# A change to a kernel

A Trainium2 kernel in Tile. Each change is traced through the code before it is run; then its result is given, and at the end why.

## The inputs

From the reference program:

~~~python
kernel_name = 'mk_cond_resid_d2_seqx_r2_4a87ed'
_drawn_inputs = setup_inputs
def setup_inputs(seed: int=0):
    np.random.seed(seed)
    _w = jnp.asarray
    def _rec_inputs():
        import jax
        import jax.numpy as jnp
        _rk = jax.random.key(seed)
        x = -0.000125 + 0.9999 * jax.random.normal(jax.random.fold_in(_rk, 1), (4, 1024, 512), jnp.float32)
        _lenS = 1024 - jax.random.randint(jax.random.fold_in(_rk, 7), (4,), 0, max(1, 1024 // 4) + 1, jnp.int32)
        _lenS2 = 1024 - jax.random.randint(jax.random.fold_in(_rk, 8), (4,), 0, max(1, 1024 // 4) + 1, jnp.int32)
        cond_1024 = 0.00513981 + 1.0024 * jax.random.normal(jax.random.fold_in(_rk, 11), (4, 512), jnp.float32)
        return (x, cond_1024)
    x, cond_1024 = _rec_inputs()
    def _L0_cond_setup():
        import jax, jax.numpy as jnp
        import numpy as np
        IN_FEATURES = 512
        OUT_FEATURES = 512
        BATCH = 32
        SEQ = 512
        EPS = 1e-08
        key = jax.random.key(seed)
        k1, k2, k3 = jax.random.split(key, 3)
        Efou = jax.random.normal(k1, (BATCH, SEQ, IN_FEATURES), dtype=jnp.float32)
        y = jax.random.normal(k2, (BATCH, IN_FEATURES), dtype=jnp.float32)
        weight = jax.random.normal(k3, (IN_FEATURES, OUT_FEATURES), dtype=jnp.float32)
        return {'Efou': Efou, 'y': y, 'weight': weight}
    _L0_cond_all = _L0_cond_setup()
    _L0_cond_in = {k: v for k, v in _L0_cond_all.items() if k in ('weight',)}
    del _L0_cond_all
    def _L1_cond_setup():
        import jax, jax.numpy as jnp
        import numpy as np
        D, HS, HE, E, K = (512, 1024, 512, 8, 2)
        B, T = (4, 512)
        N_SHARED = 1
        key = jax.random.key(seed)
        ks = jax.random.split(key, 9)
        g = lambda k, shape, s: jax.random.normal(k, shape, jnp.float32) * s
        return {'x': g(ks[0], (B, T, D), 1.0), 't_emb': g(ks[1], (B, D), 1.0), 'router_W': g(ks[2], (2 * D, E), 0.01), 'router_bias': jnp.zeros((E,), jnp.float32), 'w1': g(ks[3], (D, HS), 0.02), 'w3': g(ks[4], (D, HS), 0.02), 'w2': g(ks[5], (HS, D), 0.02), 'W1e': g(ks[6], (E, D, HE), 0.02), 'W2e': g(ks[7], (E, HE, D), 0.02)}
    _L1_cond_all = _L1_cond_setup()
    _L1_cond_in = {k: v for k, v in _L1_cond_all.items() if k in ('router_W', 'router_bias', 'w1', 'w3', 'w2', 'W1e', 'W2e')}
    del _L1_cond_all
    return {'x': x, 'cond_1024': cond_1024, 'L0_cond_weight': _L0_cond_in['weight'], 'L1_cond_router_W': _L1_cond_in['router_W'], 'L1_cond_router_bias': _L1_cond_in['router_bias'], 'L1_cond_w1': _L1_cond_in['w1'], 'L1_cond_w3': _L1_cond_in['w3'], 'L1_cond_w2': _L1_cond_in['w2'], 'L1_cond_W1e': _L1_cond_in['W1e'], 'L1_cond_W2e': _L1_cond_in['W2e']}
def setup_inputs(seed=0):
    import zlib
    import numpy as np
    out = dict(_drawn_inputs(seed))
    spreads = {'L1_cond_router_bias': (0.0, 0.769)}
    factors = {'L1_cond_router_W': 19.985}
    for name, (base, spread) in spreads.items():
        noise = np.random.default_rng([zlib.crc32(name.encode()), seed]).standard_normal(out[name].shape)
        drawn = base * np.exp(spread * noise) if base else spread * noise
        out[name] = jnp.asarray(drawn.astype(out[name].dtype))
    for name, factor in factors.items():
        out[name] = (out[name] * factor).astype(out[name].dtype)
    return out
~~~

## The kernel

This version passes the check below. Parts that the changes do not touch are left out, as marked.

~~~python
import math
from contextlib import ExitStack
import concourse.bass as bass
import concourse.tile as tile
from concourse import mybir
from concourse._compat import with_exitstack
from concourse.bass import ds, ts
FP = mybir.dt.float32
I32 = mybir.dt.int32
U32 = mybir.dt.uint32
AF = mybir.ActivationFunctionType
ALU = mybir.AluOpType
AX = mybir.AxisListType
P = 128
Q = 32
TB = 512
GS = 256
EPS = 1e-8
DENOM_MIN = 1e-9
LOWEST = -3.0e38
TAIL = 2
WARM = 5
@with_exitstack
def kernel_body(
# ... lines 25 to 33 left out
    w2: bass.AP,
    w1e: bass.AP,
    w2e: bass.AP,
    out: bass.AP,
):
    nc = tc.nc
    B, S, D = x.shape
    HS = w1.shape[1]
    E, _, HE = w1e.shape
    N = B * S
    KC = D // P
    NB = N // TB
    NS = TB // P
    NT = N // P
    BPB = S // TB
    HSC = HS // P
    HC = HE // P
    SUB = GS // P
    SEGS = GS // Q
    SURE = 2 * N // GS
    NSLOT = SURE + E - 1
    ROWS = NSLOT * GS
    LINES = ROWS // Q
# ... lines 57 to 62 left out
    const = ctx.enter_context(tc.tile_pool(name="const", bufs=1))
    big_pool = ctx.enter_context(tc.tile_pool(name="big", bufs=1))
    keep = ctx.enter_context(tc.tile_pool(name="keep", bufs=1))
    shw = ctx.enter_context(tc.tile_pool(name="shw", bufs=1))
    dram = ctx.enter_context(tc.tile_pool(name="dram", bufs=1, space=bass.MemoryType.DRAM))
    ps_a = ctx.enter_context(tc.tile_pool(name="ps_a", bufs=4, space=bass.MemoryType.PSUM))
    ps_b = ctx.enter_context(tc.tile_pool(name="ps_b", bufs=1, space=bass.MemoryType.PSUM))
    def bank_a(name):
        return ps_a.tile([P, TB], FP, tag="a", name=name)
    turns = []
    def bank_b(name, n=None):
        if n is None:
            n = len(turns) % 4
            turns.append(name)
        return ps_b.tile([P, TB], FP, tag=f"b{n}", name=name)
    x1_d = dram.tile([N, D], FP, name="x1_d")
    ys_d = dram.tile([ROWS, D], FP, name="ys_d")
    base_d = dram.tile([early * TB, D], FP, name="base_d")
    w1e_d = dram.tile([E * P, KC * HE], FP, name="w1e_d")
    tok_d = dram.tile([ROWS, 1], I32, name="tok_d")
    x1_segs = x1_d.rearrange("n (g c) -> (n g) c", c=P)
    def rows_to_features(eng, tile_ap, dram_2d):
        v = dram_2d.rearrange("(g k j) o -> g j k o", g=KC, k=KC, j=Q)
        for g in range(KC):
            eng.dma_start(out=tile_ap[ts(g, Q)], in_=v[g])
    def load_segments(eng, tile_ap, dram_rows):
        v = dram_rows.rearrange("(q i) (g c) -> g i q c", i=Q, c=P)
        for g in range(KC):
            eng.dma_start(out=tile_ap[ts(g, Q)], in_=v[g])
    def store_segments(eng, dram_rows, tile_ap):
        v = dram_rows.rearrange("(q i) (g c) -> g i q c", i=Q, c=P)
        for g in range(KC):
            eng.dma_start(out=v[g], in_=tile_ap[ts(g, Q)])
    big = [big_pool.tile([P, KC, TB], FP, name=f"big{i}") for i in range(early)]
    PAIRS = early // 2
    idx = [const.tile([P, NT], I32, name=f"idx{i}") for i in range(2)]
    gate = [const.tile([P, NT], FP, name=f"gate{i}") for i in range(2)]
    addr = [const.tile([P, NT], I32, name=f"addr{i}") for i in range(2)]
    owner = const.tile([1, NSLOT], I32, name="owner")
    spare = const.tile([1, 1], I32, name="spare")
    toks = const.tile([P, LINES], I32, name="toks")
    toks_raw = const.tile([P, LINES], I32, name="toks_raw")
    bias_sb = const.tile([P, E], FP, name="bias_sb")
    score = const.tile([P, NT, E], FP, name="score")
    dmod = const.tile([P, KC * B], FP, name="dmod")
    t_logit = const.tile([P, B, E], FP, name="t_logit")
    w13 = [shw.tile([P, KC, HS], FP, name=f"w{i}_sb") for i in (1, 3)]
    w2_sb = shw.tile([P, HSC, D], FP, name="w2_sb")
    SEG = TB // Q * P
    seg3 = shw.tile([P, 3 * SEG], FP, name="seg3")
    w0t = shw.tile([P, KC * D], FP, name="w0t")
    x1T6 = keep.tile([P, KC, TB], FP, name="x1T6")
    zeros = w0t[:, 3 * KC // 2 * TB // 2 :]
    lin_ctx = ctx.enter_context(ExitStack())
    lin0 = lin_ctx.enter_context(tc.tile_pool(name="lin0", bufs=1))
    late2 = lin_ctx.enter_context(tc.tile_pool(name="late2", bufs=2))
    lin = lin_ctx.enter_context(tc.tile_pool(name="lin", bufs=2))
    cond_sb = late2.tile([B, D], FP, tag="partial", name="cond_sb")
    cond_p = late2.tile([B, KC, P], FP, tag="partial", name="cond_p")
    w0sq = lin0.tile([P, KC, KC, P], FP, tag="w0sq", name="w0sq")
    ident4 = lin0.tile([B, B], FP, name="ident4")
    w0_sb = w0t.rearrange("p (k d) -> p k d", k=KC)
    condT = lin0.tile([P, KC, B], FP, name="condT")
    ysT = lin0.tile([P, KC, B], FP, name="ysT")
    ys2 = lin0.tile([P, KC, Q], FP, name="ys2")
    var = lin0.tile([P, KC * B], FP, name="var")
    newt = lin0.tile([P, KC * B], FP, name="newt")
    prod = lin0.tile([P, KC, B, E], FP, name="prod")
    rw_sb = lin0.tile([P, KC, E], FP, name="rw_sb")
    rw_pad = lin0.tile([P, KC, Q], FP, name="rw_pad")
    fold = lin0.tile([P, E], FP, name="fold")
    segs, xTs, x1T = {}, {}, {}
    HALF = TB // 2
    HU, KH, TH = HSC // 2, KC // 2, TB // 2
    def new_seg(blk):
        segs[blk] = seg3[:, ts((blk + 1) % 3, SEG)].rearrange("p (q c) -> p q c", c=P)
    def load_segments_part(eng, blk, lo, n, g):
        v = x_f[ds(blk * TB + lo, n)].rearrange("(q i) (g c) -> g i q c", i=Q, c=P)
        eng.dma_start(out=segs[blk][ts(g, Q), ds(lo // Q, n // Q)], in_=v[g])
    def load_x(eng, blk):
        new_seg(blk)
        for g in range(KC):
            load_segments_part(eng, blk, 0, TB, g)
    def load_w0(eng, g, lo, hi):
        v = w0.rearrange("(g k j) o -> g j k o", g=KC, k=KC)
        eng.dma_start(out=w0_sb[ts(g, Q), lo:hi, :], in_=v[g][:, lo:hi, :])
    nc.sync.dma_start(out=cond_sb, in_=cond)
    new_seg(0)
    for g in range(KC):
        load_w0(nc.sync, g, 0, 1)
    for g in range(KC):
        load_segments_part(nc.scalar, 0, 0, HALF, g)
    for g in range(KC):
        load_w0(nc.sync, g, 1, KC)
    idle = x1T6[:, 0, :]
    nc.vector.memset(idle, 0.0)
    pz = bank_b("pz")
    for _ in range(WARM // 2):
        nc.tensor.matmul(pz, lhsT=idle[:, :P], rhs=idle, start=True, stop=True)
    nc.scalar.activation(newt, idle[:, : KC * B], AF.Square)
    nc.gpsimd.memset(ident4, 0.0)
# ... lines 164 to 166 left out
    ones = const.tile([P, 2 * P], FP, name="ones")
    nc.gpsimd.memset(ones, 1.0)
    nc.gpsimd.memset(fold, 0.0)
    for k in range(KC):
# ... lines 171 to 178 left out
        )
    rows_to_features(nc.gpsimd, rw_sb, router_w[ds(D, D)])
    nc.gpsimd.memset(rw_pad, 0.0)
    rows_to_features(nc.gpsimd, rw_pad[:, :, :E], router_w[:D])
# ... lines 183 to 195 left out
    before = const.tile([P, P], FP, name="before")
# ... lines 197 to 200 left out
    falling = const.tile([P, NT, E], FP, name="falling")
    for e in range(E):
        nc.gpsimd.memset(falling[:, :, e : e + 1], float(E - e))
    steps = const.tile([P, NSLOT], FP, name="steps")
    nc.gpsimd.iota(steps, pattern=[[1, NSLOT]], base=0, channel_multiplier=0, allow_small_or_imprecise_dtypes=True)
    token = const.tile([P, NT], I32, name="token")
    nc.gpsimd.iota(token, pattern=[[P, NT]], base=0, channel_multiplier=1)
    part = const.tile([P, 1], FP, name="part")
# ... lines 209 to 212 left out
    def by_chunk(ap):
        return ap.rearrange("p (g k j) -> p k g j", g=KC, k=KC)
    def new_wm(b):
        return lin.tile([P, KC, KC, P], FP, tag="wm", name=f"wm{b}")
    def modulate(wm, b, k):
        nc.vector.tensor_scalar(
            wm[:, k].rearrange("p k (g j) -> p k g j", g=KC),
            by_chunk(w0_sb[:, k, :]),
            ysT[:, k, b : b + 1],
            None,
            ALU.mult,
        )
    def new_xT(blk):
        xTs[blk] = lin.tile([P, KC, TB], FP, tag="xT", name=f"xT{blk}")
    def turn_x(blk, k, lo=0, n=TB):
        nc.vector.transpose(xTs[blk][:, k, ds(lo, n)], segs[blk][:, ds(lo // Q, n // Q), ts(k, Q)])
# ... lines 229 to 254 left out
    norm_part = late2.tile([P, TB], FP, tag="partial", name="norm_part")
    def norm_by_chunk():
        pn = bank_b("pn")
        for k in range(KC):
            nc.tensor.matmul(
                pn[ts(k, Q)],
                lhsT=ys2[:, k, :],
                rhs=w0sq[:, k].rearrange("p c f -> p (c f)"),
                start=True,
                stop=True,
                tile_position=(0, k * Q),
            )
        nc.scalar.activation(norm_part, pn, AF.Copy)
# ... lines 268 to 291 left out
    def residual(blk, oc, pa):
        b = blk // BPB
        nc.vector.scalar_tensor_tensor(
            x1T[blk][:, oc, :], pa, dmod[:, ds(oc * B + b, 1)], xTs[blk][:, oc, :], ALU.mult, ALU.add
        )
    def turn_back(blk, ks):
        if blk not in backs:
            backs[blk] = late2.tile([P, TB // Q, P], FP, tag="back", name=f"back{blk}")
        for k in ks:
            nc.vector.transpose(backs[blk][:, :, ts(k, Q)], x1T[blk][:, k, :])
        if ks[-1] == KC - 1:
            store_segments(nc.sync, x1_d[ts(blk, TB)], backs[blk])
    partial = {}
    def logits_by_chunk(blk):
# ... lines 306 to 315 left out
        partial[blk] = late2.tile([P, TB], FP, tag="partial", name=f"partial{blk}")
        nc.scalar.activation(partial[blk], pq, AF.Copy)
    prs = {}
    def fold_logits(blk, s):
        if s == 0:
            prs[blk] = bank_b(f"pr{blk}")
        nc.tensor.matmul(prs[blk][:, ds(s * E, E)], lhsT=partial[blk][:, ts(s, P)], rhs=fold, start=True, stop=True)
        if s == NS - 1:
            b = blk // BPB
            nc.vector.tensor_tensor(
                score[:, ts(blk, NS), :],
                prs[blk][:, : NS * E].rearrange("p (s e) -> p s e", e=E),
                t_logit[:, b : b + 1, :].to_broadcast([P, NS, E]),
                ALU.add,
            )
    LO, HI = slice(0, TH), slice(TH, TB)
    t_of = {}
    t_tiles = [w0t[:, : 3 * KH * TH]]
    begun = set()
    def token_sum(blk):
        b = x1T[blk]
        nc.vector.tensor_tensor(b[:, :KH, HI], b[:, KH:, HI], b[:, :KH, HI], ALU.subtract)
        begun.add(blk)
    def token_sums(blk):
        b = x1T[blk]
        k1, k2 = slice(0, KH), slice(KH, KC)
        v = t_tiles[blk % 2].rearrange("p (n k t) -> p n k t", n=3, k=KH)
        t1, t2, t4 = (v[:, n] for n in range(3))
        sub = lambda o, i0, i1: nc.vector.tensor_tensor(o, i0, i1, ALU.subtract)
        if blk not in begun:
            token_sum(blk)
        nc.vector.tensor_tensor(t2, b[:, k1, HI], b[:, k1, LO], ALU.add)
        sub(t1, b[:, k2, HI], t2)
        sub(t4, b[:, k2, LO], t2)
        t_of[blk] = (t1, t2, b[:, k1, HI], t4)
    def s_views(i, u):
        n = KH * P
        return [seg3[:, ds(((u * 2 + i) * 3 + m) * n, n)].rearrange("p (k c) -> p k c", k=KH) for m in range(3)]
    def weight_sums(u, matrices=(0, 1)):
        for i in matrices:
            s1, s2, s4 = s_views(i, u)
            a11, a12, a21, a22 = (
                w13[i][:, k, ts(2 * u + m, P)] for m in range(2) for k in (slice(0, KH), slice(KH, KC))
            )
            nc.vector.tensor_tensor(s1, a21, a22, ALU.add)
            nc.vector.tensor_tensor(s2, s1, a11, ALU.subtract)
            nc.vector.tensor_tensor(a21, a11, a21, ALU.subtract)
            nc.vector.tensor_tensor(s4, a12, s2, ALU.subtract)
    backs = {}
    for blk in range(NB):
# ... lines 366 to 370 left out
        else:
            x1T[blk] = lin0.tile([P, KC, TB], FP, tag="w0sq", name=f"x1T{blk}")
# ... lines 373 to 375 left out
        def product(oc, k, lo=0, n=TB):
            nc.tensor.matmul(
                pas[oc][:, ds(lo, n)],
                lhsT=wms[b][:, k, oc, :],
                rhs=xTs[blk][:, k, ds(lo, n)],
                start=(k == 0),
                stop=(k == KC - 1),
            )
# ... lines 384 to 430 left out
    def wide(v):
        return v.unsqueeze(2).to_broadcast([P, NT, E])
    later = {}
    rt_ctx = ctx.enter_context(ExitStack())
    def pair_tile(name):
        return later["row"].tile([P, 2, D], FP, tag="row", name=name)
    def open_pools():
        lin_ctx.close()
        later["row"] = ctx.enter_context(tc.tile_pool(name="row", bufs=4))
        sums = ctx.enter_context(tc.tile_pool(name="sums", bufs=1))
        hs = sums.tile([P, 3 * TH], FP, name="hs")
        more = sums.tile([P, 11 * TH], FP, name="more")
        later["hs"] = [hs[:, ts(n, TH)] for n in range(3)]
        later["more"] = [more[:, ts(n, TH)] for n in range(11)] + [falling.rearrange("p t e -> p (t e)")]
        work = ctx.enter_context(tc.tile_pool(name="work", bufs=1))
        t_tiles.append(work.tile([P, 3 * KH * TH], FP, name="t1"))
        hgh = work.tile([P, 3, 2 * TB], FP, name="hgh")
        later["both"] = [hgh[:, i : i + 2, :].rearrange("p i (m t) -> p i m t", m=2) for i in range(2)]
        later["g"] = hgh[:, 1, :]
        later["h"] = [hgh[:, 2 * i, :] for i in range(2)]
        rt = rt_ctx.enter_context(tc.tile_pool(name="rt", bufs=1))
        for name in ("sel", "hit", "one", "two"):
            later[name] = rt.tile([P, NT, E], FP, name=name)
        for name in ("picked", "run"):
            later[name] = rt.tile([P, E, NT], FP, name=name)
        for name in ("top", "den", "live", "half"):
            later[name] = rt.tile([P, NT], FP, name=name)
        for name in ("cnt", "shift", "ns", "upto"):
            later[name] = rt.tile([P, E], FP, name=name)
        later["last"] = rt.tile([P, E + 1], FP, name="last")
        later["full"] = rt.tile([P, E, N // GS], FP, name="full")
        later["edge"] = rt.tile([P, N // GS], FP, name="edge")
        later["own"] = rt.tile([P, NSLOT, E], FP, name="own")
        later["ownf"] = rt.tile([P, NSLOT], FP, name="ownf")
        later["high"] = [rt.tile([P, NT], I32, name=f"high{i}") for i in range(2)]
        later["low"] = [rt.tile([P, NT], I32, name=f"low{i}") for i in range(2)]
        later["addr"] = addr
        later["toks_raw"] = toks_raw
    def sigmoid():
        nc.scalar.activation(score, score, AF.Sigmoid)
    def pick(onehot):
        sel, hit, top = later["sel"], later["hit"], later["top"]
        nc.vector.tensor_reduce(top, sel, AX.X, ALU.max)
        nc.vector.tensor_tensor(hit, sel, wide(top), ALU.is_equal)
        nc.vector.tensor_tensor(hit, hit, falling, ALU.mult)
        nc.vector.tensor_reduce(top, hit, AX.X, ALU.max)
        nc.vector.tensor_tensor(onehot, falling, wide(top), ALU.is_equal)
    def pick_first():
        nc.vector.tensor_tensor(later["sel"], score, bias_sb.unsqueeze(1).to_broadcast([P, NT, E]), ALU.add)
        pick(later["one"])
    def pick_second():
        one, two, sel = later["one"], later["two"], later["sel"]
        nc.vector.scalar_tensor_tensor(sel, one, LOWEST, sel, ALU.mult, ALU.add)
        pick(two)
    def count():
        one, two, picked, run, last, cnt = (later[n] for n in ("one", "two", "picked", "run", "last", "cnt"))
        nc.vector.tensor_tensor(picked.rearrange("p e t -> p t e"), one, two, ALU.add)
        nc.vector.tensor_tensor_scan(
            run.rearrange("p e t -> p (e t)"), ones, picked.rearrange("p e t -> p (e t)"), 0.0, ALU.mult, ALU.add
        )
        nc.vector.memset(last[:, 0:1], 0.0)
        nc.vector.tensor_copy(last[:, 1:].unsqueeze(2), run[:, :, NT - 1 : NT])
        nc.vector.tensor_tensor(cnt, last[:, 1:], last[:, :E], ALU.subtract)
    def across():
        pp = bank_a("pp")
        later["pp"] = pp
        nc.tensor.matmul(pp[:, :E], lhsT=before, rhs=later["cnt"], start=True, stop=True)
        nc.tensor.matmul(pp[:, ds(E, E)], lhsT=ones[:, :P], rhs=later["cnt"], start=True, stop=True)
    def slots_of_experts():
        pp, cnt, shift, last, edge, full, ns, upto, own, ownf = (
            later[n] for n in ("pp", "cnt", "shift", "last", "edge", "full", "ns", "upto", "own", "ownf")
        )
        nc.vector.tensor_tensor(shift, pp[:, :E], last[:, :E], ALU.subtract)
        nc.vector.tensor_copy(cnt, pp[:, ds(E, E)])
        nc.vector.tensor_scalar(edge, steps[:, : N // GS], float(GS), None, ALU.mult)
        nc.vector.tensor_tensor(
            full,
# ... lines 508 to 519 left out
        nc.vector.tensor_reduce(ownf, own, AX.X, ALU.add)
        nc.vector.tensor_scalar(owner, ownf[0:1, :], float(E - 1), None, ALU.min)
        nc.vector.tensor_scalar(spare, upto[0:1, E - 1 : E], float(SURE), None, ALU.subtract)
    def positions():
        run, picked, shift, upto, ns, hit, top = (
            later[n] for n in ("run", "picked", "shift", "upto", "ns", "hit", "top")
        )
        nc.vector.tensor_tensor(upto, upto, ns, ALU.subtract)
        nc.vector.scalar_tensor_tensor(shift, upto, float(GS), shift, ALU.mult, ALU.add)
        nc.vector.tensor_tensor(run, run, picked, ALU.subtract)
        nc.vector.tensor_tensor(run, run, shift.unsqueeze(2).to_broadcast([P, E, NT]), ALU.add)
        for onehot, i in ((later["one"], 0), (later["two"], 1)):
            nc.vector.tensor_tensor(hit, onehot, run.rearrange("p e t -> p t e"), ALU.mult)
            nc.vector.tensor_reduce(top, hit, AX.X, ALU.add)
            nc.vector.tensor_copy(idx[i], top)
    def halves():
        for i in range(2):
            nc.vector.tensor_scalar(later["high"][i], idx[i], 5, None, ALU.arith_shift_right)
            nc.vector.tensor_scalar(later["low"][i], idx[i], Q - 1, None, ALU.bitwise_and)
    def gates():
        hit, den, live, top, half = (later[n] for n in ("hit", "den", "live", "top", "half"))
        for onehot, g in ((later["one"], gate[0]), (later["two"], gate[1])):
            nc.vector.tensor_tensor(hit, onehot, score, ALU.mult)
            nc.vector.tensor_reduce(g, hit, AX.X, ALU.add)
        nc.vector.tensor_tensor(den, gate[0], gate[1], ALU.add)
        nc.vector.tensor_scalar(live, den, DENOM_MIN, None, ALU.is_gt)
        nc.vector.tensor_scalar(den, den, DENOM_MIN, None, ALU.add)
        nc.vector.reciprocal(top, den)
        nc.vector.tensor_tensor(top, top, live, ALU.mult)
        nc.vector.tensor_scalar(half, live, -0.5, 0.5, ALU.mult, ALU.add)
        for g in gate:
            nc.vector.tensor_tensor(g, g, top, ALU.mult)
            nc.vector.tensor_tensor(g, g, half, ALU.add)
            nc.vector.tensor_scalar(g, g, third, None, ALU.mult)
    def load_spare():
        later["spare"] = nc.values_load(spare[0:1, 0:1], min_val=0, max_val=E - 1)
    scatters = []
    def scatter(first, n):
        part_ = slice(first, first + n)
        for i in range(2):
            nc.vector.scalar_tensor_tensor(
                later["addr"][i][:, part_],
                later["low"][i][:, part_],
                float(LINES),
                later["high"][i][:, part_],
                ALU.mult,
                ALU.add,
            )
        for t in range(first, first + n):
            for i in range(2):
                ins = nc.gpsimd.indirect_dma_start(
                    out=tok_d,
                    out_offset=bass.IndirectOffsetOnAxis(ap=later["addr"][i][:, t : t + 1].bitcast(U32), axis=0),
                    in_=token[:, t : t + 1],
                    in_offset=None,
                    bounds_check=ROWS - 1,
                )
                for other in scatters:
                    tc.declare_no_dep(ins.ins, other.ins, reason="positions are distinct")
                scatters.append(ins)
    def read_tokens():
        raw = later["toks_raw"]
        v = tok_d.rearrange("(i l) o -> i (l o)", i=Q)
        for g in range(KC):
            nc.sync.dma_start(out=raw[ts(g, Q)], in_=v)
    def segment_index(lo, hi):
        nc.vector.tensor_scalar(toks[:, lo:hi], later["toks_raw"][:, lo:hi], float(KC), part, ALU.mult, ALU.add)
    pumps, passed = {}, []
    def pump():
        if not passed:
            return
        for works in pumps.get(passed[0], ()):
            for work in works:
                work()
        passed[0] += 1
    held, base = {}, {}
    def as_pair(rows_d, first):
        return rows_d[ds(first, 2 * P)].rearrange("(s p) d -> p s d", p=P)
    def fetch_pairs(blk, tiles=None, eng=nc.sync):
        base[blk] = tiles or [pair_tile(f"base{blk}_{m}") for m in range(2)]
        for m, r in enumerate(base[blk]):
            eng.dma_start(out=r, in_=as_pair(x1_d, blk * TB + m * TH))
    def out_tiles(u):
        return later["more"][3 * u : 3 * u + 3]
    def out_sums(u):
        t1, t2, t4 = out_tiles(u)
        b1, b2 = w2_sb[:, 2 * u, :], w2_sb[:, 2 * u + 1, :]
        b11, b12, b21, b22 = b1[:, LO], b1[:, HI], b2[:, LO], b2[:, HI]
        nc.vector.tensor_tensor(b12, b22, b12, ALU.subtract)
        nc.vector.tensor_tensor(t2, b12, b11, ALU.add)
        nc.vector.tensor_tensor(t1, b22, t2, ALU.subtract)
        nc.vector.tensor_tensor(t4, b21, t2, ALU.subtract)
    class Shared:
        sums = {}
        def __init__(self, blk, u):
            self.blk, self.u = blk, u
            self.has_seven = self.begun = False
            self.final = blk == NB - 1 and u == HU - 1
            self.closes = u == (HU - 2 if blk == NB - 1 else HU - 1)
        def product(self, out, i, n, start):
            blk, u = self.blk, self.u
            b = x1T[blk]
            k1, k2 = slice(0, KH), slice(KH, KC)
            c1, c2 = ts(2 * u, P), ts(2 * u + 1, P)
            w = w13[i]
            if n == 1:
                lhs, rhs = w[:, k1, c1], b[:, k1, LO]
            elif n == 2:
                lhs, rhs = w[:, k2, c1], b[:, k2, LO]
            else:
                t1, t2, t3, t4 = t_of[blk]
                s1, s2, s4 = s_views(i, u)
                lhs, rhs = {
                    3: (s4, b[:, k2, HI]),
                    4: (w[:, k2, c2], t4),
                    5: (s1, t1),
                    6: (s2, t2),
                    7: (w[:, k1, c2], t3),
                }[n]
            for k in range(KH):
                nc.tensor.matmul(
                    out,
                    lhsT=lhs[:, k, :],
                    rhs=rhs[:, k, :],
                    start=start and k == 0,
                    stop=k == KH - 1,
                    skip_group_check=not start,
                )
        def pair(self, bank, n, start):
            for spot, i in enumerate(self.turn):
                self.product(bank[:, spot], i, n, start and spot == 0)
        def begin(self):
            if self.begun:
                return
            self.begin_chain()
            self.begin_two()
        def bank(self, name):
            return bank_a(f"{name}_{self.blk}_{self.u}").rearrange("p (i t) -> p i t", i=2)
        def begin_chain(self):
            self.turn = (1, 0) if self.at % 2 == 0 else (0, 1)
            self.chain = self.bank("ch")
            self.pair(self.chain, 1, True)
        def begin_two(self):
            self.two = self.bank("tw")
            self.pair(self.two, 2, True)
            self.begun = True
        def sevens(self):
            self.seven = self.bank("se")
            self.pair(self.seven, 7, True)
            self.has_seven = True
        def evict(self, m, cols):
            nc.scalar.activation(self.both[:, :, m, cols], self.chain, AF.Copy)
        def add(self, bank, m, cols):
            r = self.both[:, :, m, cols]
            nc.vector.tensor_tensor(r, bank, r, ALU.add)
        def rest(self, prev, task, following=None):
            self.both = later["both"][self.at % 2]
            g, h = (self.both[:, self.turn.index(i)] for i in range(2))
            gate_bank, value_bank = (self.chain[:, self.turn.index(i)] for i in range(2))
            self.h = h
            none = (lambda: None, lambda: None)
            if prev is not None:
                parts = prev.parts()
            else:
                parts = [(following.begin_chain, none[1]), (following.begin_two, none[1]), none, none]
            self.evict(0, LO)
            self.pair(self.chain, 6, False)
            if not self.has_seven:
                self.sevens()
            self.add(self.two, 0, LO)
            pump()
            self.evict(1, LO)
            mm, drain = parts[0]
            mm()
            drain()
            self.pair(self.chain, 5, False)
            self.evict(1, HI)
            mm, drain = parts[1]
            mm()
            self.add(self.seven, 1, HI)
            drain()
            pump()
            self.pair(self.chain, 3, False)
            nc.scalar.activation(g[:, 0, HI], gate_bank, AF.Silu)
            nc.scalar.activation(g[:, 0, LO], g[:, 0, LO], AF.Silu)
            mm, drain = parts[2]
            mm()
            nc.vector.tensor_tensor(h[:, 0, HI], g[:, 0, HI], value_bank, ALU.mult)
            nc.vector.tensor_tensor(h[:, 0, LO], g[:, 0, LO], h[:, 0, LO], ALU.mult)
            drain()
            task(2 * self.at)
            pump()
            self.pair(self.seven, 4, False)
            mm, drain = parts[3]
            mm()
            self.add(self.seven, 1, LO)
            nc.scalar.activation(g[:, 1, :], g[:, 1, :], AF.Silu)
            drain()
            nc.vector.tensor_tensor(h[:, 1, :], g[:, 1, :], h[:, 1, :], ALU.mult)
            if not self.final:
                self.hidden_sums()
            task(2 * self.at + 1)
            pump()
        def hidden_sums(self):
            s1, s2, s4 = later["hs"]
            h = self.h
            a11, a12, a21, a22 = h[:, 0, LO], h[:, 1, LO], h[:, 0, HI], h[:, 1, HI]
            nc.vector.tensor_tensor(s1, a21, a22, ALU.add)
            nc.vector.tensor_tensor(s2, s1, a11, ALU.subtract)
            nc.vector.tensor_tensor(a21, a11, a21, ALU.subtract)
            nc.vector.tensor_tensor(s4, a12, s2, ALU.subtract)
        def parts(self):
            return [(lambda i=i: self.seconds(i), lambda i=i: self.drain(i)) for i in range(4)]
        def seconds(self, part):
            blk, u, h = self.blk, self.u, self.h
# ... lines 735 to 739 left out
            chain, two, seven, four = self.bank2
            a11, a12, a21, a22 = h[:, 0, LO], h[:, 1, LO], h[:, 0, HI], h[:, 1, HI]
            b1, b2 = w2_sb[:, 2 * u, :], w2_sb[:, 2 * u + 1, :]
            s1, s2, s4 = later["hs"]
            t1, t2, t4 = out_tiles(u)
            for out, a, b, start in (
                [(chain, a11, b1[:, LO], True), (two, a12, b2[:, LO], u == 0)],
                [(seven, a21, b1[:, HI], u == 0), (chain, s2, t2, False)],
                [(chain, s1, t1, False)],
                [(chain, s4, b2[:, HI], False), (four, a22, t4, u == 0)],
            )[part]:
                for s in range(2):
                    nc.tensor.matmul(
                        out[:, s],
                        lhsT=a[:, ts(s, P)],
                        rhs=b,
                        start=start and s == 0,
                        stop=True,
                        skip_group_check=not (start and s == 0),
                    )
        def drain(self, part):
            blk = self.blk
            chain, two, seven, four = self.bank2
            each = [(chain, 0, LO)], [(chain, 1, LO)], [(chain, 1, HI)], [(chain, 0, HI)]
            whole = [(two, 0, LO)], [(seven, 1, HI)], [(seven, 1, LO)], [(four, 1, LO)]
            for bank, m, half in each[part] + (whole[part] if self.closes else []):
                r = base[blk][m][:, :, half]
                nc.vector.scalar_tensor_tensor(r, bank, third, r, ALU.mult, ALU.add)
            if part == 3 and self.closes and blk < NB - 1:
                self.store()
        def finish(self):
# ... lines 771 to 781 left out
            for s in range(NS):
                r = base[blk][s // 2][:, s % 2]
                nc.vector.scalar_tensor_tensor(r, banks[s], third, r, ALU.mult, ALU.add)
                eng = (nc.sync, nc.scalar)[s % 2]
                eng.dma_start(out=out_f[ds(blk * TB + s * P, P)], in_=r)
        def store(self):
            blk = self.blk
            for m, r in enumerate(base[blk]):
                nc.sync.dma_start(out=as_pair(base_d if blk < early else out_f, blk * TB + m * TH), in_=r)
    weights, rows, xg = {}, {}, {}
    def expert(j):
        weights[j] = ((big[2], big[3]), (big[4], big[5]), (big[1], big[0]))[j % PAIRS]
        return nc.values_load(owner[0:1, j : j + 1], engines=[mybir.EngineType.SP], min_val=0, max_val=E - 1)
    def fetch_first(j):
        ev = expert(j)
        v = w1e_d.rearrange("(e p) (k h) -> e p k h", e=E, k=KC)
        nc.sync.dma_start(out=weights[j][0], in_=v[ds(ev, 1)][0])
    def arrange(e, g):
        v = w1e.rearrange("e (g k j) h -> e g j k h", g=KC, k=KC, j=Q)
        nc.scalar.dma_start(
            out=w1e_d[ds(e * P + g * Q, Q)].rearrange("j (k h) -> j k h", k=KC), in_=v[e, g]
        )
    def fetch_second(j):
        ev = expert(j)
        nc.sync.dma_start(out=weights[j][1], in_=w2e.rearrange("e (k p) d -> e p k d", p=P)[ds(ev, 1)][0])
    def fetch_weights(j):
        fetch_first(j)
        fetch_second(j)
    def gather_early(j, lo, n):
        segment_index(j * SEGS + lo, j * SEGS + lo + n)
        gather_rows(j, lo, n)
    def gather_rows(j, lo=0, n=SEGS):
        seg = later["xseg"][j % 3]
        for q in range(lo, lo + n):
            c = j * SEGS + q
            nc.gpsimd.indirect_dma_start(
                out=seg[:, q, :],
                out_offset=None,
                in_=x1_segs,
                in_offset=bass.IndirectOffsetOnAxis(ap=toks[:, c : c + 1].bitcast(U32), axis=0),
                bounds_check=N * KC - 1,
            )
        rows[j] = seg
    def turn_rows(j):
        xg[j] = later["xg"][j % 2]
        for k in range(KC):
            nc.vector.transpose(xg[j][:, k, :], rows[j][:, :, ts(k, Q)])
    class Slot:
        def __init__(self, j):
            self.j, self.end = j, NSLOT
        def begin(self):
            self.h = later["h"][self.at % 2].rearrange("p (c t) -> p c t", c=HC)
            self.stage1(0)
        def stage1(self, c):
            j = self.j
            per = TB // GS
            i = c % per
            if i == 0:
                self.ph = ps_a.tile([P, per, GS], FP, tag="a", name=f"ph{j}_{c}")
            for k in range(KC):
                nc.tensor.matmul(
                    self.ph[:, i],
                    lhsT=weights[j][0][:, k, ts(c, P)],
                    rhs=xg[j][:, k, :],
                    start=(k == 0),
                    stop=(k == KC - 1),
                )
            if i == per - 1:
                nc.scalar.activation(self.h[:, ds(c - i, per), :], self.ph, AF.Gelu)
        def rest(self, prev, task):
            parts = [lambda mm=mm, drain=drain: (mm(), drain()) for mm, drain in prev.parts()]
            parts[0]()
            self.stage1(1)
            if self.j + 1 < self.end:
                turn_rows(self.j + 1)
            if self.j + 3 < self.end:
                gather_rows(self.j + 3)
            self.blocks()
            self.row_sum()
            parts[1]()
            self.stage1(2)
            parts[2]()
            self.weight_sums()
            self.stage1(3)
            parts[3]()
            if self.j + 3 < self.end and self.j != SURE - 1:
                fetch_first(self.j + 3)
            task(2 * self.at)
            task(2 * self.at + 1)
        def blocks(self):
            k1, k2 = slice(0, HC // 2), slice(HC // 2, HC)
            t1, t2 = slice(0, P), slice(P, GS)
            h, w = self.h, weights[self.j][1]
            self.a11, self.a12, self.a21, self.a22 = h[:, k1, t1], h[:, k2, t1], h[:, k1, t2], h[:, k2, t2]
            self.b11, self.b12, self.b21, self.b22 = w[:, k1, LO], w[:, k1, HI], w[:, k2, LO], w[:, k2, HI]
            g = later["g"].rearrange("p (n k t) -> p n k t", k=HC // 2, t=P)
            self.s1, self.s2, self.s4, self.s3 = (g[:, n] for n in range(4))
            v = t_tiles[0].rearrange("p (n k t) -> p n k t", n=3, k=HC // 2)
            self.t1, self.t2, self.t4 = (v[:, n] for n in range(3))
        def row_sum(self):
            nc.vector.tensor_tensor(self.s3, self.a11, self.a21, ALU.subtract)
        def weight_sums(self):
            nc.vector.tensor_tensor(self.t1, self.b12, self.b11, ALU.subtract)
            nc.vector.tensor_tensor(self.t2, self.b22, self.t1, ALU.subtract)
            nc.vector.tensor_tensor(self.b12, self.b22, self.b12, ALU.subtract)
        def other_sums(self):
            nc.vector.tensor_tensor(self.t4, self.b21, self.t2, ALU.subtract)
            nc.vector.tensor_tensor(self.s1, self.a21, self.a22, ALU.add)
            nc.vector.tensor_tensor(self.s2, self.s1, self.a11, ALU.subtract)
            nc.vector.tensor_tensor(self.s4, self.a12, self.s2, ALU.subtract)
        def product(self, out, a, b, start):
            for k in range(HC // 2):
                nc.tensor.matmul(
                    out,
                    lhsT=a[:, k, :],
                    rhs=b[:, k, :],
                    start=start and k == 0,
                    stop=k == HC // 2 - 1,
                    skip_group_check=not start,
                )
        def evict(self, r, cols):
            nc.scalar.activation(self.r[r][:, cols], self.chain[:, LO], AF.Copy)
        def add(self, r, cols, half):
            nc.vector.tensor_tensor(self.r[r][:, cols], self.other[:, half], self.r[r][:, cols], ALU.add)
        def parts(self):
            return [(part, lambda: None) for part in (self.part0, self.part1, self.part2, self.part3)]
        def part0(self):
            j = self.j
            self.pair = pair_tile(f"yr{j}")
            self.r = [self.pair[:, s] for s in range(SUB)]
            self.chain, self.other = bank_b(f"yc{j}"), bank_b(f"yo{j}")
            self.other_sums()
            self.product(self.chain[:, LO], self.a11, self.b11, True)
            self.evict(0, LO)
            self.product(self.other[:, HI], self.s3, self.b12, True)
        def part1(self):
            self.product(self.chain[:, LO], self.s2, self.t2, False)
            self.evict(1, LO)
            self.product(self.other[:, LO], self.a12, self.b21, False)
            self.add(0, LO, LO)
        def part2(self):
            self.product(self.chain[:, LO], self.s1, self.t1, False)
            self.evict(1, HI)
            self.add(1, HI, HI)
        def part3(self):
            j = self.j
            self.product(self.chain[:, LO], self.s4, self.b22, False)
            self.evict(0, HI)
            self.product(self.other[:, HI], self.a22, self.t4, False)
            self.add(1, LO, HI)
            nc.scalar.dma_start(out=as_pair(ys_d, j * GS), in_=self.pair)
            if j + 3 < self.end and j != SURE - 2:
                fetch_second(j + 3)
    picks = {}
    order = []
    def gather_picks(t):
        if t < early * NS and t % 2 == 0:
            n = t // 2 % 5
            pair = big[early - 1][:, 2 * n : 2 * n + 2, :] if n < 2 else pair_tile(f"sum{t}")
# ... lines 941 to 944 left out
        spot = len(order) % 8 * 2
        order.append(t)
        picks[t] = [big[1 + (spot + i) // KC][:, (spot + i) % KC, :] for i in range(2)]
        for i in range(2):
            at = later["addr"][i][:, t : t + 1]
            nc.vector.tensor_copy(at, idx[i][:, t : t + 1])
            nc.gpsimd.indirect_dma_start(
                out=picks[t][i],
                out_offset=None,
                in_=ys_d,
                in_offset=bass.IndirectOffsetOnAxis(ap=at.bitcast(U32), axis=0),
                bounds_check=ROWS - 1,
            )
    def add_picks(t):
        for i, y in enumerate(picks.pop(t)):
            r = held[t // 2][:, t % 2]
            nc.vector.scalar_tensor_tensor(r, y, gate[i][:, t : t + 1], r, ALU.mult, ALU.add)
        if t < early * NS and t % 2 == 1:
            nc.sync.dma_start(out=as_pair(out_f, (t - 1) * P), in_=held.pop(t // 2))
    def open_slot_pools():
        rt_ctx.close()
        slot = ctx.enter_context(tc.tile_pool(name="slot", bufs=1))
        xg0 = slot.tile([P, KC, GS], FP, name="xg0")
        xg1 = t_tiles[1][:, : KC * GS].rearrange("p (k t) -> p k t", k=KC)
        later["xg"] = [xg0, xg1]
        later["segs"] = slot.tile([P, 3 * SEGS, P], FP, name="xsegs")
        later["xseg"] = [later["segs"][:, ts(i, SEGS), :] for i in range(3)]
    last_blk = NB - 1
    def reload_last():
        fetch_pairs(early, base[early], nc.gpsimd)
        load_segments(nc.gpsimd, later["segs"][:, : TB // Q, :], x1_d[ts(last_blk, TB)])
    def reload_w2():
        nc.sync.dma_start(out=w2_sb[:, HSC - 2, HI], in_=w2[ds((HSC - 2) * P, P), HI])
    def spare_pair(i):
        return later["segs"].rearrange("p q c -> p (q c)")[:, ts(i, 2 * D)].rearrange("p (s d) -> p s d", s=2)
    def turn_last():
        x1T[last_blk] = big[0]
        for k in range(KC):
            nc.vector.transpose(big[0][:, k, :], later["segs"][:, : TB // Q, ts(k, Q)])
        fetch_pairs(last_blk, [spare_pair(m) for m in range(2)])
    units = [Shared(blk, u) for blk in range(early) for u in range(HU)]
    units += [Slot(j) for j in range(SURE)]
    late = len(units)
    units += [Shared(blk, u) for blk in range(early, NB) for u in range(HU)]
    for i, unit in enumerate(units):
        unit.at = i
    tasks = {i: [] for i in range(2 * len(units))}
    def run_tasks(i):
        for task in tasks[i]:
            task()
    def clear_rows(i):
        nc.scalar.dma_start(out=ys_d[ds(SURE * GS + i * P, P)], in_=zeros)
    for u, work in (
        (0, [lambda: out_sums(0)]),
        (1, [lambda: weight_sums(3, (0,))]),
        (2, [lambda: weight_sums(3, (1,)), lambda: out_sums(1)]),
        (3, [sigmoid, pick_first]),
        (4, [pick_second]),
        (5, [lambda: out_sums(2), count]),
        (6, [across, slots_of_experts]),
        (7, [lambda: out_sums(3), positions]),
        (8, [halves, gates, load_spare]),
        (6 * HU + 2, [lambda: nc.vector.memset(zeros, 0.0)]),
        (8 * HU + 1, [lambda: fetch_weights(0)]),
        (6 * HU + 2, [read_tokens]),
        (6 * HU + 4, [open_slot_pools]),
        (10 * HU + 3, [lambda: segment_index(3 * SEGS, LINES)]),
        (10 * HU + 1, [lambda: fetch_first(1)]),
        (10 * HU + 4, [lambda: fetch_first(2)]),
        (10 * HU + 4, [lambda: turn_rows(0)]),
        (2 * early * HU - 1, [lambda: fetch_second(1)]),
        (2 * early * HU, [lambda: fetch_second(2)]),
        (2 * late, [reload_last]),
        (2 * late - 1, [lambda: token_sum(early)]),
        (2 * late + 3, [turn_last]),
        (2 * late + 5, [lambda: token_sums(last_blk)]),
        (2 * (late + HU + 1), [reload_w2]),
    ):
        tasks[u] += work
    for i in range((NSLOT - SURE) * SUB):
        tasks[6 * HU + 4 + i].append(lambda i=i: clear_rows(i))
    for i in range(6):
        tasks[6 * HU + 4 + 2 * i].append(lambda i=i: gather_early(i // 2, i % 2 * SEGS // 2, SEGS // 2))
    for i in range(NT // 2):
        tasks[9 + i].append(lambda i=i: scatter(2 * i, 2))
    for i in range(E * KC):
        tasks[2 * HU + 2 + i * 5 // 8].append(lambda i=i: arrange(i // KC, i % KC))
    for blk in range(1, early):
        tasks[2 * blk * HU - 3].append(lambda blk=blk: token_sums(blk))
    for blk in range(early):
        tasks[2 * blk * HU].append(lambda blk=blk: fetch_pairs(blk))
    mine = list(range(early * NS))
    mine = [early * NS + i for i in range(NS)] + mine[:-NS] + list(range(NT - NS, NT)) + mine[-NS:]
    points = 4 * TAIL * HU
    for i, t in enumerate(mine):
        p = i * (points - 7) // len(mine)
        pumps.setdefault(p, ([], []))[1].append(lambda t=t: gather_picks(t))
        pumps.setdefault(p + 6, ([], []))[0].append(lambda t=t: add_picks(t))
    for s in range(NS):
        fold_logits(NB - 2, s)
# ... lines 1045 to 1049 left out
    weight_sums(2)
    open_pools()
    prev = None
    for u, unit in enumerate(units):
        if u == late:
            for n in tc.Switch(later["spare"], E):
                prev.end = SURE + n
                last = prev
                if n > 1:
                    fetch_second(SURE + 1)
                if n > 2:
                    fetch_first(SURE + 2)
                for j in range(SURE, SURE + n):
                    slot = Slot(j)
                    slot.at, slot.end = prev.at + 1 + j - SURE, SURE + n
                    slot.begin()
                    slot.rest(last, lambda i: None)
                    last = slot
                for mm, drain in last.parts():
                    mm()
                    drain()
            prev = None
        if u > 0:
            unit.begin()
        if u == late:
            passed.append(0)
            base[early] = [spare_pair(2), pair_tile("base1")]
            token_sums(early)
            unit.sevens()
        if prev is None:
            unit.rest(prev, run_tasks, units[u + 1])
        else:
# ... lines 1082 to 1084 left out
_INS = [
# ... lines 1086 to 1096 left out
_OUTS = [((4, 1024, 512), "float32")]
def kernel(**inputs):
# ... lines 1099 to 1102 left out
    from concourse.bass_utils import run_bass_kernel_spmd as _run
    nc = _bacc.Bacc("TRN2", target_bir_lowering=False, num_devices=1)
    arrays, args = {}, []
    for name in _INS:
        a = _np.ascontiguousarray(inputs[name])
        arrays[f"in_{name}_dram"] = a
        args.append(nc.dram_tensor(f"in_{name}_dram", a.shape, _mybir.dt.from_np(a.dtype), kind="ExternalInput").ap())
    for i, (shape, dtype) in enumerate(_OUTS):
        dt = _mybir.dt.from_np(_np.dtype(dtype))
        args.append(nc.dram_tensor(f"out_{i}_dram", shape, dt, kind="ExternalOutput").ap())
# ... lines 1113 to 1115 left out
    got = tuple(r.results[0][f"out_{i}_dram"] for i in range(len(_OUTS)))
    return got[0]
~~~

## The check

Each version is built for the chip and then run in the instruction-level simulator with its race detector on. The run must end, and the outputs must be finite and agree with the reference within bounds. A version can fail by a data race, a semaphore race, a deadlock, NaN or inf, wrong values, a read of memory that it has not written, or a refusal by the build. The simulator fills memory that was never written with NaN and refuses most reads of bytes that still belong to an earlier tile. Tile gives a tile its slot at its first write; tiles of one tag take their slots in the order in which the code first writes them, while other ready work may be reordered; a deadlock over slots is found when the kernel is built.

## Change 1, to the kernel above

~~~diff
--- before.py
+++ after.py
@@ -78,7 +78,6 @@
     x1_d = dram.tile([N, D], FP, name="x1_d")
     ys_d = dram.tile([ROWS, D], FP, name="ys_d")
     base_d = dram.tile([early * TB, D], FP, name="base_d")
-    w1e_d = dram.tile([E * P, KC * HE], FP, name="w1e_d")
     tok_d = dram.tile([ROWS, 1], I32, name="tok_d")
     x1_segs = x1_d.rearrange("n (g c) -> (n g) c", c=P)
     def rows_to_features(eng, tile_ap, dram_2d):
@@ -537,10 +536,12 @@
             nc.vector.tensor_scalar(later["high"][i], idx[i], 5, None, ALU.arith_shift_right)
             nc.vector.tensor_scalar(later["low"][i], idx[i], Q - 1, None, ALU.bitwise_and)
     def gates():
-        hit, den, live, top, half = (later[n] for n in ("hit", "den", "live", "top", "half"))
+        hit = later["hit"]
         for onehot, g in ((later["one"], gate[0]), (later["two"], gate[1])):
             nc.vector.tensor_tensor(hit, onehot, score, ALU.mult)
             nc.vector.tensor_reduce(g, hit, AX.X, ALU.add)
+    def norm_gates():
+        den, live, top, half = (later[n] for n in ("den", "live", "top", "half"))
         nc.vector.tensor_tensor(den, gate[0], gate[1], ALU.add)
         nc.vector.tensor_scalar(live, den, DENOM_MIN, None, ALU.is_gt)
         nc.vector.tensor_scalar(den, den, DENOM_MIN, None, ALU.add)
@@ -653,6 +654,9 @@
                 return
             self.begin_chain()
             self.begin_two()
+        @property
+        def both(self):
+            return later["both"][self.at % 2]
         def bank(self, name):
             return bank_a(f"{name}_{self.blk}_{self.u}").rearrange("p (i t) -> p i t", i=2)
         def begin_chain(self):
@@ -673,7 +677,6 @@
             r = self.both[:, :, m, cols]
             nc.vector.tensor_tensor(r, bank, r, ALU.add)
         def rest(self, prev, task, following=None):
-            self.both = later["both"][self.at % 2]
             g, h = (self.both[:, self.turn.index(i)] for i in range(2))
             gate_bank, value_bank = (self.chain[:, self.turn.index(i)] for i in range(2))
             self.h = h
@@ -682,7 +685,8 @@
                 parts = prev.parts()
             else:
                 parts = [(following.begin_chain, none[1]), (following.begin_two, none[1]), none, none]
-            self.evict(0, LO)
+            if not self.begun:
+                self.evict(0, LO)
             self.pair(self.chain, 6, False)
             if not self.has_seven:
                 self.sevens()
@@ -713,6 +717,8 @@
             mm, drain = parts[3]
             mm()
             self.add(self.seven, 1, LO)
+            if following is not None:
+                following.evict(0, LO)
             nc.scalar.activation(g[:, 1, :], g[:, 1, :], AF.Silu)
             drain()
             nc.vector.tensor_tensor(h[:, 1, :], g[:, 1, :], h[:, 1, :], ALU.mult)
@@ -794,13 +800,9 @@
         return nc.values_load(owner[0:1, j : j + 1], engines=[mybir.EngineType.SP], min_val=0, max_val=E - 1)
     def fetch_first(j):
         ev = expert(j)
-        v = w1e_d.rearrange("(e p) (k h) -> e p k h", e=E, k=KC)
-        nc.sync.dma_start(out=weights[j][0], in_=v[ds(ev, 1)][0])
-    def arrange(e, g):
-        v = w1e.rearrange("e (g k j) h -> e g j k h", g=KC, k=KC, j=Q)
-        nc.scalar.dma_start(
-            out=w1e_d[ds(e * P + g * Q, Q)].rearrange("j (k h) -> j k h", k=KC), in_=v[e, g]
-        )
+        va = w1e.rearrange("e (g k j) h -> e g j k h", g=KC, k=KC, j=Q)
+        for g in range(KC):
+            nc.sync.dma_start(out=weights[j][0][ts(g, Q)], in_=va[ds(ev, 1), g][0])
     def fetch_second(j):
         ev = expert(j)
         nc.sync.dma_start(out=weights[j][1], in_=w2e.rearrange("e (k p) d -> e p k d", p=P)[ds(ev, 1)][0])
@@ -854,7 +856,7 @@
             self.stage1(1)
             if self.j + 1 < self.end:
                 turn_rows(self.j + 1)
-            if self.j + 3 < self.end:
+            if self.j + 3 < self.end and self.j != SURE - 1:
                 gather_rows(self.j + 3)
             self.blocks()
             self.row_sum()
@@ -864,7 +866,7 @@
             self.weight_sums()
             self.stage1(3)
             parts[3]()
-            if self.j + 3 < self.end and self.j != SURE - 1:
+            if self.j + 3 < self.end and self.j not in (SURE - 2, SURE - 1):
                 fetch_first(self.j + 3)
             task(2 * self.at)
             task(2 * self.at + 1)
@@ -1002,8 +1004,9 @@
         (4, [pick_second]),
         (5, [lambda: out_sums(2), count]),
         (6, [across, slots_of_experts]),
-        (7, [lambda: out_sums(3), positions]),
-        (8, [halves, gates, load_spare]),
+        (7, [lambda: out_sums(3), positions, halves]),
+        (8, [load_spare, gates]),
+        (9, [norm_gates]),
         (6 * HU + 2, [lambda: nc.vector.memset(zeros, 0.0)]),
         (8 * HU + 1, [lambda: fetch_weights(0)]),
         (6 * HU + 2, [read_tokens]),
@@ -1027,8 +1030,6 @@
         tasks[6 * HU + 4 + 2 * i].append(lambda i=i: gather_early(i // 2, i % 2 * SEGS // 2, SEGS // 2))
     for i in range(NT // 2):
         tasks[9 + i].append(lambda i=i: scatter(2 * i, 2))
-    for i in range(E * KC):
-        tasks[2 * HU + 2 + i * 5 // 8].append(lambda i=i: arrange(i // KC, i % KC))
     for blk in range(1, early):
         tasks[2 * blk * HU - 3].append(lambda blk=blk: token_sums(blk))
     for blk in range(early):
@@ -1056,8 +1057,10 @@
                 prev.end = SURE + n
                 last = prev
                 if n > 1:
+                    fetch_first(SURE + 1)
                     fetch_second(SURE + 1)
                 if n > 2:
+                    gather_rows(SURE + 2)
                     fetch_first(SURE + 2)
                 for j in range(SURE, SURE + n):
                     slot = Slot(j)
~~~

### Trace

1. The hunks in order.
 - The DRAM tile `w1e_d` goes.
 - `gates` is split into `gates` and `norm_gates` (rt tiles `hit`, `den`, `live`, `top`, `half`, plus `gate`).
 - `Shared.both` becomes a property over `later["both"]`, and the assignment in `rest` goes.
 - `self.evict(0, LO)` in `rest` becomes conditional on `not self.begun`.
 - `following.evict(0, LO)` is added late in `rest`, when `following` is given.
 - `fetch_first` reads `w1e` directly with four DMAs on sync. `arrange` and its tasks go.
 - In `Slot.rest`, `gather_rows(self.j + 3)` is skipped at SURE-1, and `fetch_first` also at SURE-2.
 - Tasks 7, 8 and 9 are rearranged.
 - The Switch gains `fetch_first(SURE + 1)` and `gather_rows(SURE + 2)`.

2. Numbers. N = 4096, D = 512, KC = 4, HS = 1024, HSC = 8, HU = 4, E = 8, SURE = 2*4096/256 = 32, NSLOT = 39, LINES = 312. The rotation `weights[j]` has three entries with `% PAIRS`, and `big[5]` is used, so `early` = 6 fits NB - TAIL. Then there are 24 Shared units, 32 Slots, `late` = 56, and 8 more Shared units.

3. Is the new `fetch_first` laid out as before? The removed staging put feature g*128 + k*32 + j of expert e at row e*128 + g*32 + j, column block k. The new source `va[ds(ev, 1), g][0]` has shape [32, 4, 512] as (j, k, h), and the destination `weights[j][0][ts(g, Q)]` is 32 partitions by [4, 512]. Partition g*32 + j, chunk k, receives the same element. The last dim is contiguous in 512 floats, and SBUF partitions come from dim 0 only. `w1e` is a kernel input, so no earlier write is needed, and the DRAM dependency on `arrange` disappears together with its reader. No printed line uses `w1e_d` any more.

4. Does the gate split lose an ordering? Task 7 runs `positions` and then `halves`. `positions` writes `idx`, and `halves` reads `idx` into `high` and `low`. Task 8 runs `load_spare`, whose `spare` was written in task 6, and then `gates`, which leaves raw scores in `gate`. Task 9 gets `norm_gates` first because the table loop runs before the scatter loop appends. `scatter(0, 2)` then reads `high` and `low` from task 7. `add_picks` uses `gate` only after unit 56. The rt tiles live until `open_slot_pools` at task 28. `top` is reused in program order on VectorE, with Tile's dependencies. This part is sound.

5. Does the Switch have every operand? Slot 30 formerly issued `fetch_first(33)`; now the branch for n > 1 does, before slot 32 begins. Slot 31 formerly gathered slot 34's rows; now n > 2 does. Its buffer is `xseg[34 % 3]` = 1, last used by slot 31's rows, which `turn_rows(31)` consumed during slot 30. Rows 33 are gathered in slot 30 and turned in slot 32. For n = 1 only slot 32 runs, with `fetch_first(32)` issued in slot 29. For n = 3, slot 33 turns rows 34, which the branch gathered. For n = 7, slot 32 gathers 35 as before. Each name has a writer ahead of its reader.

6. Does the property resolve? `self.both[:, :, m, cols]` reads `later["both"][self.at % 2]`. `at` is assigned to every unit before the loop, and no printed line still assigns `self.both`. The views are `hgh[:, 0:2]` and `hgh[:, 1:3]`, sharing plane 1. For an even `at`, `turn` = (1, 0) puts g in plane 1 and h in plane 0; for an odd one, g is in plane 1 and h in plane 2. The early eviction for unit 1 overwrites plane 1, m = 0, LO. Unit 0 reads that region last in `nc.vector.tensor_tensor(h[:, 0, LO], g[:, 0, LO], h[:, 0, LO], ALU.mult)`, which precedes it in the code. The remaining Silu touches `g[:, 1, :]`. The WAR is tracked by Tile, so this overlap is harmless.

7. Who evicts the chain for a unit at all? The line is now `if not self.begun:` / `self.evict(0, LO)`. The flag is set in `begin_two`: `self.two = self.bank("tw")` ... `self.begun = True`. Case u = 2: the loop calls `unit.begin()`, which runs `begin_chain` and `begin_two`, so `begun` is True when `rest` starts and the eviction is skipped. Case u = 1: unit 0 has `prev is None`, passes `units[u + 1]`, starts both banks of unit 1 and then calls `following.evict(0, LO)`, so skipping is right there.

8. Case u = 0: could `begun` be False? The loop does not call `begin` for u = 0, and lines 1045 to 1049, which probably start it, are left out. The printed code still decides. `rest` reads `self.two` in `self.add(self.two, 0, LO)`, and only `begin_two` assigns it, which also sets `begun`. Either unit 0 is begun and its eviction is skipped, or `self.two` does not exist. The passing code has it, so `begun` is True.

9. Could an unseen line evict for unit 0 instead? The eviction writes `later["both"]`, which is created in `open_pools`. The call to `open_pools()` follows the left-out lines, and the loop begins straight after it. In the old version, `evict` before `rest` would also have lacked `self.both`. Those lines are unchanged, so no eviction for unit 0 exists.

10. Following unit 0 on the machine: `self.pair(self.chain, 6, False)`, then `self.add(self.two, 0, LO)`. That is `tensor_tensor(r, bank, r, ALU.add)` with r = `hgh[:, 0:2]`, m = 0, columns 0 to 255. `hgh` comes from the `work` pool opened moments earlier, and no printed line writes it before this instruction. Its input r is therefore unwritten for the new tile. The space opens after `lin_ctx.close()`, so the bytes are either left by the closed linear-phase pools or never written at all. The first is a read the simulator refuses; in the second the bytes hold the NaN fill.

11. Later units, for completeness. Unit 56 is begun by `unit.begin()` just before its `rest`, and it too finds `begun` True, so its region holds whatever the Slots left in `hgh`. Units from 2 on depend on left-out lines 1082 to 1084 for any `following` argument. Without one they add onto stale data from two units earlier, which would be finite but wrong. All of these come after unit 0.

12. Weighing. The expert fetch, gate split and Switch moves close. The skipped eviction is certain and does not depend on schedule, and it is met first at unit 0's `add` on a region of `hgh` that nothing wrote. A refused read of unwritten or foreign bytes is the expected first failure. NaN is the next possibility if the read itself is let through, and wrong values only come after that.

Verdict before the run: it reads memory that it has not written, or goes out of bounds (chance of passing: 3 in 100).

### Result

The version read memory that it had not written, or went out of bounds.

~~~text
RuntimeError: Attempt to read data for sbuf tensor hgh_795 (id: 84) accessed memory that's potentially conflicting with
  - wm2_444 (line 215, id: 63)
  - wm3_560 (line 215, id: 70)
~~~

## Trying a fix

Step 10 found this: `hgh_795` is the unwritten region read by unit 0's `add`, and `wm2_444` and `wm3_560` are former `lin` owners of its bytes. `begun` does not mean evicted; a separate flag must, which also covers step 11's later units.

~~~diff
--- before.py
+++ after.py
@@ -615,5 +615,5 @@
         def __init__(self, blk, u):
             self.blk, self.u = blk, u
-            self.has_seven = self.begun = False
+            self.has_seven = self.begun = self.evicted = False
             self.final = blk == NB - 1 and u == HU - 1
             self.closes = u == (HU - 2 if blk == NB - 1 else HU - 1)
@@ -686,5 +686,5 @@
             else:
                 parts = [(following.begin_chain, none[1]), (following.begin_two, none[1]), none, none]
-            if not self.begun:
+            if not self.evicted:
                 self.evict(0, LO)
             self.pair(self.chain, 6, False)
@@ -720,4 +720,5 @@
             if following is not None:
                 following.evict(0, LO)
+                following.evicted = True
             nc.scalar.activation(g[:, 1, :], g[:, 1, :], AF.Silu)
             drain()
~~~

Units 0 and 56, and every unit not evicted by its predecessor, again write their region before `add` reads it. Units 1 and 57 keep the early eviction, taken before product 6 joins their chain; its overwrite of plane 1 waits for the last read there. No tile or bank is added. The remaining risk is a hidden fault in the Switch's moved fetches or the direct `w1e` loads, which look sound in the code, so passing is likely. Chance of passing: 88 in 100.

The patched version passed the check.

The pass confirms that the fault was the missing copy, and shows no second fault in the check's run; the patched version was not run on a chip. The patch cures the fault: `evicted` is set beside the early copy alone, so each Shared unit makes its `evict(0, LO)` copy once. It gives up neither the early copy for units 1 and 57 nor any other hunk. The gate, fetch and Switch hunks were tested only together.

## Why change 1 failed

The deciding rule is the code's own write before read, which the simulator enforces: `tensor_tensor(r, bank, r, ALU.add)` takes r as an input, so the chain's copy must fill r first. Before the change an unconditional `self.evict(0, LO)` in `Shared.rest` protected the add. By the code a chip would be harmed: leftover bytes would replace the chain's first product in the sum (not run).

The trace in hindsight. Steps 7 to 10 decided it. Step 10 left open foreign bytes or NaN; the message settles foreign bytes. It does not name the instruction, so that the add is the reader comes from the code.

Step 11 is false in "stale data from two units earlier". Both views share plane 1, where every Shared unit keeps g, so for units following another Shared unit the stale values there come from the unit just before; only the h plane, 0 or 2, dates from two units back. Step 11 is also too wide in "Units from 2 on": the printed `unit.rest(prev, run_tasks, units[u + 1])` gives unit 57 to unit 56 as `following`, so the copy for unit 57 is made without any left-out line.

Steps 8, 9 and 11 touch left-out lines; steps 8 and 9 argue from printed ones, and step 11 keeps its condition open.

To carry over. When a copy that initialises an accumulator becomes conditional because an earlier unit may already have done it, check that the flag is true only when that copy has been issued, and trace every unit for which no earlier unit issues it, the first unit included.
